# A change to a kernel

A Trainium2 kernel in Tile for eight cores. Each change is traced through the code before it is run; then its result is given, and at the end why.

## The inputs

From the reference program:

~~~python
kernel_name = 'mk_prb_d1_jaxref_r4_26b9dd'
~~~

The reference program's inputs, by name, type and shape, before any split over the cores:

~~~text
L0_attn_x: bfloat16 [2, 2048, 256]
L0_attn_context: bfloat16 [2, 512, 256]
L0_attn_Wqkvu: bfloat16 [1024, 256]
L0_attn_bqkvu: bfloat16 [1024]
L0_attn_Wout: bfloat16 [256, 256]
L0_attn_bout: bfloat16 [256]
L0_attn_theta: bfloat16 [16, 1, 16]
L0_attn_ln_w: bfloat16 [256]
L0_attn_ln_b: bfloat16 [256]
L0_ffn_W_r: bfloat16 [256, 256]
L0_ffn_W_k: bfloat16 [256, 256]
L0_ffn_W_v: bfloat16 [256, 256]
L0_ffn_mu_r: bfloat16 [256]
L0_ffn_mu_k: bfloat16 [256]
~~~

## The kernel

This version passes the check below.

~~~python
import math
import ml_dtypes
import numpy as np
import concourse.bass as bass
from concourse import mybir
from concourse.libnrt import PhysicalAddress, get_dma_mask_from_physical, logical_to_physical_core_id
F32 = mybir.dt.float32
BF = mybir.dt.bfloat16
AF = mybir.ActivationFunctionType
OP = mybir.AluOpType
ET = mybir.EngineType
CORES = ("core_a", "core_b", "hbm")
NC = 8
EPS = 1e-5
TWO_PI = 6.283185
MAGIC = 12582912.0
def input_shard_spec():
    return {
        "L0_attn_x": (None, CORES, None),
        "L0_attn_Wout": (CORES, None),
        "L0_ffn_W_r": (CORES, None),
        "L0_ffn_W_k": (CORES, None),
        "L0_ffn_W_v": (CORES, None),
    }
def _consts():
    p = np.arange(128)
    c = np.zeros((128, 100), np.float32)
    for core in range(1, NC):
        c[:, core * 8 + core - 1] = 1.0
    c[:, 64:68] = (p[:, None] // 32 == np.arange(4)[None, :])
    c[:, 68:100] = ((p[:, None] // 16) % 2 == (np.arange(32)[None, :] // 16))
    return c
def _turns():
    w = np.arange(2048, dtype=np.float64) / (2.0 * math.pi)
    rows = []
    for _ in range(3):
        piece = w.astype(ml_dtypes.bfloat16)
        rows.append(piece)
        w = w - piece.astype(np.float64)
    return np.stack(rows)
def kernel(tc, ins, outs):
    nc = tc.nc
    nc.scalar.preload_act_table_set("silu_and_others")
    cdram = nc.inline_tensor(_consts(), name="cst_f32")
    pdram = nc.inline_tensor(_turns(), name="turns_bf")
    with tc.sbuf_pool(name="cp", bufs=1) as cp, tc.psum_pool(name="ps", bufs=8) as pp, tc.manual_schedule():
        _body(tc, nc, cp, pp, ins, outs[0], cdram, pdram)
def _body(tc, nc, cp, pp, ins, out, cdram, pdram):
    x = ins["L0_attn_x"]
    bq = ins["L0_attn_bqkvu"]
    def psum(dt=F32):
        return pp.tile([128, 512 if dt == F32 else 1024], dt, name="ps", tag="ps")
    def sb(shape, dt, name):
        return cp.tile(shape, dt, name=name)
    xs = [sb([128, 2, 256], BF, f"x{b}") for b in range(2)]
    wkv = sb([128, 4, 256], BF, "wkv")
    wqu = sb([128, 4, 256], BF, "wqu")
    wb = sb([128, 256], BF, "wb")
    cst = sb([128, 100], F32, "cst")
    turns = sb([3, 2048], BF, "turns")
    theta3 = sb([3, 256], BF, "theta3")
    mur = sb([4, 128], BF, "mur")
    pvr = sb([12, 128], BF, "pvr")
    bkr = sb([1, 256], BF, "bkr")
    bvb = sb([128, 256], BF, "bvb")
    boutb = sb([128, 256], BF, "boutb")
    W = ins["L0_attn_Wqkvu"]
    D = nc.sync.dma_start
    D(out=xs[0][:], in_=x[0].rearrange("(t p) d -> p t d", p=128))
    D(out=theta3[:], in_=ins["L0_attn_theta"][:, :, :].flatten().unsqueeze(0).broadcast_to([3, 256]))
    D(out=turns[:], in_=pdram[:, :])
    D(out=xs[1][:], in_=x[1].rearrange("(t p) d -> p t d", p=128))
    D(out=wkv[:], in_=W[256:768, :].rearrange("(r p) d -> p r d", p=128))
    D(out=boutb[:], in_=ins["L0_attn_bout"][:].unsqueeze(0).broadcast_to([128, 256]))
    D(out=bkr[:], in_=bq[256:512].unsqueeze(0))
    D(out=wb[96:128, :], in_=ins["L0_ffn_W_v"][:, :])
    D(out=bvb[:], in_=bq[512:768].unsqueeze(0).broadcast_to([128, 256]))
    D(out=wqu[:, 0:2, :], in_=W[0:256, :].rearrange("(r p) d -> p r d", p=128))
    D(out=wqu[:, 2:4, :], in_=W[768:1024, :].rearrange("(r p) d -> p r d", p=128))
    for i, n in enumerate(("L0_ffn_mu_r", "L0_ffn_mu_k")):
        D(out=mur[2 * i:2 + 2 * i, :], in_=ins[n][:].rearrange("(c p) -> c p", p=128))
    D(out=cst[:], in_=cdram[:, :])
    D(out=pvr[0:8, :], in_=bq[:].rearrange("(c p) -> c p", p=128))
    for i, n in enumerate(("L0_attn_ln_w", "L0_attn_ln_b")):
        D(out=pvr[8 + 2 * i:10 + 2 * i, :], in_=ins[n][:].rearrange("(c p) -> c p", p=128))
    zed = sb([128, 512], BF, "zed")
    nc.vector.memset(zed[:], 0.0)
    ones = sb([1, 128], BF, "ones")
    nc.vector.memset(ones[:], 1.0)
    mhalf = sb([128, 2], F32, "mhalf")
    nc.vector.memset(mhalf[:], -0.5)
    halfpi = sb([128, 1], F32, "halfpi")
    nc.vector.memset(halfpi[:], math.pi / 2)
    magic = sb([128, 1], F32, "magic")
    nc.vector.memset(magic[:], MAGIC)
    ident = sb([128, 128], BF, "ident")
    def fill(n, cols=512):
        w = psum()
        for _ in range(n):
            nc.tensor.matmul(w[:, 0:cols], zed[:, 0:128], zed[:, 0:cols], start=True, stop=True)
    fill(3)
    pid_pe = nc.tensor.partition_id()
    fill(2)
    mask4 = cst[:, 64:68]
    mask2 = cst[:, 68:100]
    wkvT = sb([128, 2, 4, 128], BF, "wkvT")
    wquT = sb([128, 2, 4, 128], BF, "wquT")
    wtb = sb([128, 8, 2, 4, 32], BF, "wtb")
    sall = [sb([128, 8, 130], BF, f"sall{b}") for b in range(2)]
    pieces = [(0, 0, 0, 64), (0, 0, 64, 64), (0, 1, 0, 128), (1, 0, 0, 128), (1, 1, 0, 64), (1, 1, 64, 64)]
    ybig = [sb([pc[3], 7, 256], BF, f"ybig{i}") for i, pc in enumerate(pieces)]
    ym = [sb([128, 2, 256], BF, f"ym{b}") for b in range(2)]
    xnT = [sb([128, 2, 258], BF, f"xnT{b}") for b in range(2)]
    WO, RV, KV, WV = 0, 1, 2, 3
    with tc.collective(
        replica_groups=[list(range(NC))],
        shared_outs=[wtb[:], sall[0][:], sall[1][:]] + [y[:] for y in ybig],
        sems=9,
    ) as cc:
        nc.gpsimd.memset(ident[:], 0.0)
        nc.gpsimd.affine_select(out=ident[:], in_=ident[:], compare_op=OP.not_equal, fill=1.0, base=0, pattern=[[-1, 128]], channel_multiplier=1)
        for i, n in enumerate(("L0_attn_Wout", "L0_ffn_W_r", "L0_ffn_W_k")):
            nc.gpsimd.dma_start(out=wb[32 * i:32 * i + 32, :], in_=ins[n][:, :])
        V, A, P, T = nc.vector, nc.scalar, nc.gpsimd, nc.tensor
        yT = sb([128, 512], F32, "yT")
        ns = sb([128, 512], F32, "ns")
        ab = sb([128, 512], F32, "ab")
        tab = sb([128, 2, 2, 256], BF, "tab")
        tabT = sb([128, 2, 2, 256], BF, "tabT")
        pturn = psum()
        for t in range(2):
            T.matmul(pturn[:, 256 * t:256 * t + 256], turns[:, bass.ds(pid_pe * 256 + 128 * t, 128)], theta3[:], start=True, stop=True)
        A.activation(yT[:], pturn[:], AF.Identity, bias=magic[:])
        def w_t(src, rs=range(4)):
            pw = psum(BF)
            for r in rs:
                for c in range(2):
                    T.transpose(pw[:, 512 * c + 128 * r:512 * c + 128 * r + 128], src[:, r, 128 * c:128 * c + 128], ident[:])
            return pw
        mv1 = [sb([128, 2, 2], F32, f"mv{b}") for b in range(2)]
        rs1 = [sb([128, 2], F32, f"rs{b}") for b in range(2)]
        def stats_a(st, src):
            for t in range(2):
                V.bn_stats(st[:, t, :], src[t])
        def stats_b(st, mv, ve, rs, between=None):
            for t in range(2):
                V.bn_aggr(mv[:, t, :], st[:, t, :])
                if between:
                    next(between)
            V.tensor_scalar(ve[:], mv[:, :, 1], EPS, None, OP.add)
            P.tensor_tensor(rs[:], ve[:], mhalf[:], OP.pow)
        st1 = [sb([128, 2, 6], F32, f"st{b}") for b in range(2)]
        ve1 = [sb([128, 2], F32, f"ve{b}") for b in range(2)]
        def ln_stats_a(b):
            stats_a(st1[b], [xs[b][:, t, :] for t in range(2)])
        def ln_stats_b(b):
            stats_b(st1[b], mv1[b], ve1[b], rs1[b])
        xnl = [sb([128, 2, 256], BF, f"xn{b}") for b in range(2)]
        def ln_apply(b):
            for t in range(2):
                V.tensor_scalar(xnl[b][:, t, :], xs[b][:, t, :], mv1[b][:, t, 0:1], rs1[b][:, t:t + 1], OP.subtract, OP.mult)
        def transposes4(dst, src):
            for t in range(2):
                for c in range(2):
                    T.transpose(dst[:, c, 128 * t:128 * t + 128], src(t, c), ident[:])
        def x_t(b):
            pt = psum(BF)
            ptv = pt[:, 0:512].rearrange("p (c n) -> p c n", c=2)
            transposes4(ptv, lambda t, c: xnl[b][:, t, 128 * c:128 * c + 128])
            return ptv
        sk = [sb([128, 2, 256], BF, f"sk{b}") for b in range(2)]
        vt = [sb([128, 2, 256], BF, f"vt{b}") for b in range(2)]
        kp = [sb([128, 2, 2, 256], BF, f"kp{b}") for b in range(2)]
        msgS = [sb([128, 130], BF, f"msgS{b}") for b in range(2)]
        def kv_bias():
            pks = [psum(), psum()]
            for pk in pks:
                T.matmul(pk[:, 0:256], ones[:], bkr[:], start=True, stop=False)
            return pks, psum()
        def kv_mm(b, pk):
            pks, pv_ = pk
            def lhs(t, c):
                return xnT[b][:, c, 2 + 128 * t:130 + 128 * t]
            for t in range(2):
                for c in range(2):
                    T.matmul(pv_[:, 256 * t:256 * t + 256], lhs(t, c), wkvT[:, c, 2:4, :], start=(c == 0), stop=(c == 1))
            for t in range(2):
                for c in range(2):
                    T.matmul(pks[t][:, 0:256], lhs(t, c), wkvT[:, c, 0:2, :], start=False, stop=(c == 1))
        def kv_act(b, t, pk):
            A.activation(sk[b][:, t, :], pk[0][t][:, 0:256], AF.Silu)
        def kv_v(b, pk):
            V.tensor_tensor(vt[b][:], pk[1][:].rearrange("p (t n) -> p t n", t=2), bvb[:].unsqueeze(1).broadcast_to([128, 2, 256]), OP.add)
        def kv_rot(b, t):
            V.tensor_tensor(kp[b][:, :, t, :], sk[b][:, t, :].unsqueeze(1).broadcast_to([128, 2, 256]), tab[:, :, t, :], OP.mult)
        def s_mm(b):
            pS = psum()
            pSv = pS[:, 0:128].rearrange("p (q n) -> p q n", q=4)
            for t in range(2):
                for q in range(4):
                    c, g = q // 2, q % 2
                    for j in range(4):
                        o = 128 * c + 32 * j
                        T.matmul(
                            pSv[32 * j:32 * j + 32, q, :], kp[b][:, g, t, o:o + 32], vt[b][:, t, o:o + 32],
                            start=(t == 0 and q == 0), stop=(t == 1), skip_group_check=True, tile_position=(0, 32 * j),
                        )
            return pSv
        def s_msg(b, pSv):
            V.tensor_tensor(msgS[b][:, 0:128].rearrange("p (q n) -> p q n", q=4), pSv, mask2.unsqueeze(1).broadcast_to([128, 4, 32]), OP.mult)
        def s_send(b):
            cc.remote_dma_broadcast_einops(sall[b][:], msgS[b][:], remote_sem=cc.sems[1 + b], repeat="R p n -> S p R n")
            cc.wait_inc(cc.sems[1 + b], 16, acquire=[sall[b][:]])
        def proj_t(b, r0):
            ps = [psum(), psum()]
            for m in range(2):
                for c in range(2):
                    T.matmul(ps[m][:, 0:256], wquT[:, c, r0 + m, :], xnT[b][:, c, 2:258], start=(c == 0), stop=(c == 1))
            return ps
        qs = [sb([128, 2, 256], BF, f"qs{b}") for b in range(2)]
        qp = [sb([128, 2, 2, 256], BF, f"qp{b}") for b in range(2)]
        ut = [sb([128, 2, 256], BF, f"ut{b}") for b in range(2)]
        wow = sb([128, 2, 256], BF, "wow")
        wob = sb([128, 2, 256], BF, "wob")
        def q_act(b, ps):
            for m in range(2):
                A.activation(qs[b][:, m, :], ps[m][:, 0:256], AF.Silu, bias=pv[:, m:m + 1])
        def u_act(b, ps):
            for m in range(2):
                A.activation(ut[b][:, m, :], ps[m][:, 0:256], AF.Identity, bias=pv[:, 6 + m:7 + m])
        def wout_scale(i, dst, cs=(0, 1)):
            for c in cs:
                P.tensor_scalar(dst[:, c, :].rearrange("p (r n) -> p r n", r=8), wtb[:, :, c, WO, :], pv[:, 8 + 2 * i + c:9 + 2 * i + c], 1.0, OP.mult, OP.mult)
        dx = [sb([128, 2, 256], BF, f"dx{b}") for b in range(2)]
        mx = [[sb([128, 2, 256], BF, f"mx{b}{w}") for w in range(2)] for b in range(2)]
        mix = [[sb([128, 2, 256], BF, f"mix{b}{w}") for w in range(2)] for b in range(2)]
        def shift_diff(eng, b):
            eng.tensor_tensor(dx[b][:, :, 1:256], xnT[b][:, :, 3:258], xnT[b][:, :, 2:257], OP.subtract)
        def shift_mul(eng, b, w, cs=(0, 1)):
            for c in cs:
                if eng is A:
                    eng.activation(mx[b][w][:, c, 1:256], dx[b][:, c, 1:256], AF.Copy, scale=mu[:, w, c:c + 1])
                elif eng is P:
                    eng.tensor_scalar(mx[b][w][:, c, 1:256], dx[b][:, c, 1:256], mu[:, w, c:c + 1], 1.0, OP.mult, OP.mult)
                else:
                    eng.tensor_scalar(mx[b][w][:, c, 1:256], dx[b][:, c, 1:256], mu[:, w, c:c + 1], None, OP.mult)
        def shift_add(eng, b, w):
            eng.tensor_tensor(mix[b][w][:, :, 1:256], mx[b][w][:, :, 1:256], xnT[b][:, :, 2:257], OP.add)
        def boundary(b):
            tmp = sb([128, 2, 8], F32, f"btmp{b}")
            xp = sb([128, 2], F32, f"xp{b}")
            d0 = sb([128, 2], F32, f"d0{b}")
            m0 = sb([128, 2, 2], F32, f"m0{b}")
            V.tensor_tensor(tmp[:], sall[b][:, :, 128:130].rearrange("p r c -> p c r"), prevm[:].unsqueeze(1).broadcast_to([128, 2, 8]), OP.mult)
            yield
            V.tensor_reduce(xp[:], tmp[:], mybir.AxisListType.X, OP.add)
            yield
            V.tensor_tensor(d0[:], xnT[b][:, :, 2], xp[:], OP.subtract)
            yield
            V.tensor_tensor(m0[:], mu[:], d0[:].unsqueeze(1).broadcast_to([128, 2, 2]), OP.mult)
            yield
            for w in range(2):
                V.tensor_tensor(mix[b][w][:, :, 0], m0[:, w], xp[:], OP.add)
            yield
        def ffn_r(b):
            pr = psum()
            for t in range(2):
                for c in range(2):
                    T.matmul(pr[:, 256 * t:256 * t + 256], mix[b][0][:, c, 128 * t:128 * t + 128], wtb[:, :, c, RV, :], start=(c == 0), stop=(c == 1))
            return pr
        def ffn_k(b):
            pk = psum()
            for m in range(2):
                for c in range(2):
                    for j in range(4):
                        T.matmul(pk[32 * j:32 * j + 32, 256 * m:256 * m + 256], wtb[:, 4 * m + j, c, KV, :], mix[b][1][:, c, :], start=(c == 0), stop=(c == 1), skip_group_check=True, tile_position=(0, 32 * j))
            return pk
        kr = [sb([128, 512], BF, f"kr{b}") for b in range(2)]
        k2 = [sb([128, 2, 256], BF, f"k2{b}") for b in range(2)]
        rt = [sb([128, 512], BF, f"rt{b}") for b in range(2)]
        f = [sb([128, 512], F32, f"f{b}") for b in range(2)]
        def ffn_v(b):
            pw = psum()
            for t in range(2):
                for c in range(2):
                    T.matmul(pw[:, 256 * t:256 * t + 256], k2[b][:, c, 128 * t:128 * t + 128], wtb[:, :, c, WV, :], start=(c == 0), stop=(c == 1))
            return pw
        def s_sum(b):
            ps = psum()
            for r in range(8):
                T.matmul(ps[:, 0:128], ident[:], sall[b][:, r, 0:128], start=(r == 0), stop=(r == 7))
            return ps
        Dd = [sb([128, 4, 4, 32], BF, f"D{b}") for b in range(2)]
        def expand(b, ps):
            V.tensor_tensor(
                Dd[b][:], ps[:, 0:128].rearrange("p (q n) -> p q n", q=4).unsqueeze(2).broadcast_to([128, 4, 4, 32]),
                mask4.unsqueeze(1).unsqueeze(3).broadcast_to([128, 4, 4, 32]), OP.mult)
        def out_mm(b):
            pos = []
            for t in range(2):
                po = psum()
                for c in range(2):
                    for g in range(2):
                        T.matmul(po[:, 128 * c:128 * c + 128], qp[b][:, g, c, 128 * t:128 * t + 128], Dd[b][:, 2 * c + g].rearrange("p j n -> p (j n)"), start=(g == 0), stop=(g == 1))
                pos.append(po)
            return pos
        mv2 = [sb([128, 2, 2], F32, f"mv2{b}") for b in range(2)]
        rs2 = [sb([128, 2], F32, f"rs2{b}") for b in range(2)]
        on = [sb([128, 2, 256], BF, f"on{b}") for b in range(2)]
        z = [sb([128, 2, 256], BF, f"z{b}") for b in range(2)]
        def out_stats(b, pos, between=None):
            st = sb([128, 2, 6], F32, f"st2{b}")
            stats_a(st, [po[:, 0:256] for po in pos])
            if between:
                next(between)
            stats_b(st, mv2[b], sb([128, 2], F32, f"ve2{b}"), rs2[b], between)
        nmr = [sb([128, 2], F32, f"nmr{b}") for b in range(2)]
        def out_shift(b, ts):
            for t in ts:
                V.tensor_scalar(nmr[b][:, t:t + 1], mv2[b][:, t, 0:1], rs2[b][:, t:t + 1], -1.0, OP.mult, OP.mult)
        def out_norm(b, t, pos, eng):
            if eng is A:
                A.activation(on[b][:, t, :], pos[t][:, 0:256], AF.Identity, scale=rs2[b][:, t:t + 1], bias=nmr[b][:, t:t + 1])
            else:
                V.tensor_scalar(on[b][:, t, :], pos[t][:, 0:256], mv2[b][:, t, 0:1], rs2[b][:, t:t + 1], OP.subtract, OP.mult)
        def out_t(b, ts):
            pt = psum(BF)
            for t in ts:
                for c in range(2):
                    T.transpose(pt[:, 256 * t + 128 * c:256 * t + 128 * c + 128], on[b][:, t, 128 * c:128 * c + 128], ident[:])
            return pt
        def out_gate(b, t, pt):
            V.tensor_tensor(z[b][:, :, 128 * t:128 * t + 128], pt[:, 256 * t:256 * t + 256].rearrange("p (c n) -> p c n", c=2), ut[b][:, :, 128 * t:128 * t + 128], OP.mult)
        xb = [sb([128, 2, 256], BF, f"xb{b}") for b in range(2)]
        def x_bias(b):
            P.tensor_tensor(xb[b][:], xs[b][:], boutb[:].unsqueeze(1).broadcast_to([128, 2, 256]), OP.add)
        def residual_x(b, ts):
            pz = psum()
            sl = slice(256 * ts[0], 256 * ts[-1] + 256)
            T.matmul(pz[:, sl], ident[:], xb[b][:].rearrange("p t n -> p (t n)")[:, sl], start=True, stop=False, skip_group_check=True)
            return pz
        def residual_u(b, ts, pz):
            for t in ts:
                for c in range(2):
                    T.matmul(pz[:, 256 * t:256 * t + 256], ut[b][:, c, 128 * t:128 * t + 128], wob[:, c, :], start=False, stop=False, skip_group_check=True)
        def out_proj(b, t, pz):
            for c in range(2):
                T.matmul(pz[:, 256 * t:256 * t + 256], z[b][:, c, 128 * t:128 * t + 128], wow[:, c, :], start=False, stop=(c == 1), skip_group_check=True)
        def result(b, t, pz):
            V.tensor_tensor(ym[b][:, t, :], pz[:, 256 * t:256 * t + 256], f[b][:, 256 * t:256 * t + 256], OP.add)
        def square(b):
            A.activation(k2[b][:].rearrange("p c n -> p (c n)"), kr[b][:], AF.Square)
        def ffn_f(b, pw, t):
            sl = slice(256 * t, 256 * t + 256)
            V.scalar_tensor_tensor(f[b][:, sl], rt[b][:, sl], 1.0, pw[:, sl], OP.add, OP.mult)
        def send():
            for arm in tc.SwitchCoreId([ET.Pool, ET.SP], n=512):
                r = arm.logical % 8
                first = arm.logical - r
                phys = [logical_to_physical_core_id(first + k, arm.node_id_4, trn_type="TRN2") for k in range(8)]
                pa = PhysicalAddress.from_phys(phys[0])
                masks = [get_dma_mask_from_physical(p, phys[0]) for p in phys]
                total = sum(bin(m).count("1") for m in masks[1:])
                if r:
                    for i, (b, t, p0, n) in enumerate(pieces):
                        cc.remote_dma(ybig[i][:, r - 1, :], ym[b][p0:p0 + n, t, :], remote_sem=cc.sems[3 + i], pid=pa.pnc, routing_id=pa.rid, dma_engine_mask=masks[r])
                else:
                    rows = [out[b].rearrange("(r t p) d -> t p r d", p=128, t=2) for b in range(2)]
                    for i, (b, t, p0, n) in enumerate(pieces):
                        if i in (0, 4):
                            nc.sync.dma_start(out=out[b, 0:256].rearrange("(t p) d -> p t d", p=128), in_=ym[b][:])
                        cc.wait_inc(cc.sems[3 + i], total, acquire=[ybig[i][:]])
                        nc.sync.dma_start(out=rows[b][t, p0:p0 + n, 1:8], in_=ybig[i][:])
        pv = sb([128, 12], F32, "pv")
        mu = sb([128, 2, 2], F32, "mu")
        msgB = sb([128, 2, 4, 32], BF, "msgB")
        prevm = sb([128, 8], F32, "prevm")
        def xn1(t):
            V.tensor_scalar(xnl[1][:, t, :], xs[1][:, t, :], mv1[1][:, t, 0:1], rs1[1][:, t:t + 1], OP.subtract, OP.mult)
        ln_stats_a(0)
        ln_stats_b(0)
        ln_stats_a(1)
        pid_pool = P.partition_id()
        x_bias(0)
        fill(2)
        pwv = w_t(wkv, (2, 3))
        pwk = w_t(wkv, (0, 1))
        ln_apply(0)
        V.scalar_tensor_tensor(ns[:], yT[:], MAGIC, pturn[:], OP.subtract, OP.subtract)
        def wkv_half(copy, r, p):
            copy(wkvT[:, :, r:r + 2, :], p[:].rearrange("p (c r n) -> p c r n", c=2, r=4)[:, :, r:r + 2, :])
        wkv_half(A.copy, 2, pwv)
        wkv_half(A.copy, 0, pwk)
        ptx = x_t(0)
        pB = psum(BF)
        for c in range(2):
            T.transpose(pB[:, 128 * c:128 * c + 128], wb[:, 128 * c:128 * c + 128], ident[:])
        pBv = pB[:, 0:256].rearrange("p (c w n) -> p c w n", c=2, w=4)
        pkb = kv_bias()
        V.bn_aggr(mv1[1][:, 0, :], st1[1][:, 0, :])
        V.tensor_copy(xnT[0][:, :, 2:258], ptx)
        V.bn_aggr(mv1[1][:, 1, :], st1[1][:, 1, :])
        V.tensor_scalar(ab[:].bitcast(mybir.dt.uint32), ns[:].bitcast(mybir.dt.uint32), 0x7FFFFFFF, None, OP.bitwise_and)
        V.tensor_scalar(ve1[1][:], mv1[1][:, :, 1], EPS, None, OP.add)
        P.tensor_tensor(rs1[1][:], ve1[1][:], mhalf[:], OP.pow)
        V.tensor_copy(msgB[:], pBv)
        cc.remote_dma_broadcast_einops(wtb[:], msgB[:], remote_sem=cc.sems[0], repeat="R p c w n -> S p R c w n")
        cc.wait_inc(cc.sems[0], 16, acquire=[wtb[:]])
        shift_diff(P, 0)
        A.activation(tab[:, 1].rearrange("p t n -> p (t n)"), ns[:], AF.Sin, scale=-TWO_PI)
        kv_mm(0, pkb)
        A.activation(tab[:, 0].rearrange("p t n -> p (t n)"), ab[:], AF.Sin, scale=-TWO_PI, bias=halfpi[:])
        kv_act(0, 0, pkb)
        kv_act(0, 1, pkb)
        P.tensor_copy(prevm[:], cst[:, bass.ds(pid_pool * 8, 8)])
        x_bias(1)
        pw2 = w_t(wqu)
        pt2 = psum(BF)
        for g in (1, 0):
            ptv = pt2[:, 512 * g:512 * g + 512].rearrange("p (c n) -> p c n", c=2)
            transposes4(ptv, lambda t, c: tab[:, g, t, 128 * c:128 * c + 128])
        pM = psum(BF)
        T.transpose(pM[:, 0:4], mur[:, :], ident[0:4, 0:4])
        A.copy(msgS[0][:, 128:130], xnT[0][:, :, 257])
        kv_v(0, pkb)
        xn1(0)
        kv_rot(0, 0)
        kv_rot(0, 1)
        A.copy(mu[:], pM[:, 0:4].rearrange("p (w c) -> p w c", w=2))
        A.copy(wquT[:].rearrange("p c r n -> p (c r n)"), pw2[:])
        pS = s_mm(0)
        xn1(1)
        s_msg(0, pS)
        s_send(0)
        shift_mul(P, 0, 1)
        shift_add(P, 0, 1)
        ptx = x_t(1)
        A.copy(tabT[:].rearrange("p g c n -> p (g c n)"), pt2[:])
        pkb = kv_bias()
        V.tensor_copy(xnT[1][:, :, 2:258], ptx)
        kv_mm(1, pkb)
        shift_diff(V, 1)
        pP = psum(BF)
        T.transpose(pP[:, 0:12], pvr[:, :], ident[0:12, 0:12])
        pq = proj_t(0, 0)
        A.copy(msgS[1][:, 128:130], xnT[1][:, :, 257])
        kv_act(1, 0, pkb)
        kv_act(1, 1, pkb)
        A.copy(pv[:], pP[:, 0:12])
        q_act(0, pq)
        bd0 = boundary(0)
        kv_v(1, pkb)
        kv_rot(1, 0)
        next(bd0)
        kv_rot(1, 1)
        next(bd0)
        wout_scale(1, wob, (0,))
        P.tensor_tensor(qp[0][:, 0], qs[0][:], tabT[:, 0], OP.mult)
        psum0 = s_sum(0)
        pS = s_mm(1)
        shift_mul(V, 1, 1, (0,))
        next(bd0)
        expand(0, psum0)
        pu = proj_t(0, 2)
        s_msg(1, pS)
        s_send(1)
        wout_scale(1, wob, (1,))
        shift_mul(P, 0, 0)
        u_act(0, pu)
        next(bd0)
        V.tensor_tensor(qp[0][:, 1], qs[0][:], tabT[:, 1], OP.mult)
        next(bd0)
        pq = proj_t(1, 0)
        pos = out_mm(0)
        q_act(1, pq)
        pu1 = proj_t(1, 2)
        u_act(1, pu1)
        pkf = ffn_k(0)
        A.activation(kr[0][:], pkf[:], AF.Relu, scale=math.sqrt(0.5))
        square(0)
        psum1 = s_sum(1)
        bd1 = boundary(1)
        st2 = [sb([128, 2, 6], F32, f"st2{b}") for b in range(2)]
        ve2 = [sb([128, 2], F32, f"ve2{b}") for b in range(2)]
        def aggr(b, t):
            V.bn_aggr(mv2[b][:, t, :], st2[b][:, t, :])
        def rstd(b):
            V.tensor_scalar(ve2[b][:], mv2[b][:, :, 1], EPS, None, OP.add)
            P.tensor_tensor(rs2[b][:], ve2[b][:], mhalf[:], OP.pow)
        shift_mul(V, 1, 1, (1,))
        stats_a(st2[0], [po[:, 0:256] for po in pos])
        aggr(0, 0)
        shift_add(V, 1, 1)
        aggr(0, 1)
        wout_scale(0, wow, (0,))
        next(bd1)
        rstd(0)
        shift_add(V, 0, 0)
        next(bd1)
        V.tensor_tensor(qp[1][:], qs[1][:].unsqueeze(1).broadcast_to([128, 2, 2, 256]), tabT[:], OP.mult)
        next(bd1)
        out_shift(0, (0, 1))
        expand(1, psum1)
        next(bd1)
        wout_scale(0, wow, (1,))
        shift_mul(P, 1, 0)
        shift_add(P, 1, 0)
        pr = ffn_r(0)
        pz = [residual_x(0, (0,)), residual_x(0, (1,))]
        out_norm(0, 0, pos, A)
        out_norm(0, 1, pos, A)
        A.activation(rt[0][:], pr[:], AF.Tanh, scale=0.5)
        pw = ffn_v(0)
        pt0 = out_t(0, (0,))
        pos1 = out_mm(1)
        pt1 = out_t(0, (1,))
        residual_u(0, (0,), pz[0])
        next(bd1)
        out_gate(0, 0, pt0)
        V.bn_stats(st2[1][:, 0, :], pos1[0][:, 0:256])
        out_gate(0, 1, pt1)
        V.bn_stats(st2[1][:, 1, :], pos1[1][:, 0:256])
        out_proj(0, 0, pz[0])
        pkf = ffn_k(1)
        A.activation(kr[1][:], pkf[:], AF.Relu, scale=math.sqrt(0.5))
        square(1)
        residual_u(0, (1,), pz[1])
        out_proj(0, 1, pz[1])
        aggr(1, 0)
        aggr(1, 1)
        ffn_f(0, pw, 0)
        rstd(1)
        result(0, 0, pz[0])
        ffn_f(0, pw, 1)
        result(0, 1, pz[1])
        out_shift(1, (1,))
        pr = ffn_r(1)
        A.activation(rt[1][:], pr[:], AF.Tanh, scale=0.5)
        pz0 = residual_x(1, (0,))
        pz1 = residual_x(1, (1,))
        pw = ffn_v(1)
        out_norm(1, 0, pos1, V)
        out_norm(1, 1, pos1, A)
        residual_u(1, (0,), pz0)
        pt0 = out_t(1, (0,))
        pt1 = out_t(1, (1,))
        ffn_f(1, pw, 0)
        out_gate(1, 0, pt0)
        out_gate(1, 1, pt1)
        out_proj(1, 0, pz0)
        residual_u(1, (1,), pz1)
        out_proj(1, 1, pz1)
        ffn_f(1, pw, 1)
        result(1, 0, pz0)
        result(1, 1, pz1)
        send()
~~~

## The check

Each version is built for the chip and then run in the instruction-level simulator with its race detector on. The run must end, and the outputs must be finite and agree with the reference within bounds. A version can fail by a data race, a semaphore race, a deadlock, NaN or inf, wrong values, a read of memory that it has not written, or a refusal by the build. The simulator fills memory that was never written with NaN and refuses most reads of bytes that still belong to an earlier tile. Tile gives a tile its slot at its first write; tiles of one tag take their slots in the order in which the code first writes them, while other ready work may be reordered; a deadlock over slots is found when the kernel is built.

## Change 1, to the kernel above

~~~diff
--- before.py
+++ after.py
@@ -107,7 +107,7 @@
     wquT = sb([128, 2, 4, 128], BF, "wquT")
     wtb = sb([128, 8, 2, 4, 32], BF, "wtb")
     sall = [sb([128, 8, 130], BF, f"sall{b}") for b in range(2)]
-    pieces = [(0, 0, 0, 64), (0, 0, 64, 64), (0, 1, 0, 128), (1, 0, 0, 128), (1, 1, 0, 64), (1, 1, 64, 64)]
+    pieces = [(0, 0, 0, 64), (0, 0, 64, 64), (0, 1, 0, 128)] + [(1, t, 64 * h, 64) for t in range(2) for h in range(2)]
     ybig = [sb([pc[3], 7, 256], BF, f"ybig{i}") for i, pc in enumerate(pieces)]
     ym = [sb([128, 2, 256], BF, f"ym{b}") for b in range(2)]
     xnT = [sb([128, 2, 258], BF, f"xnT{b}") for b in range(2)]
@@ -115,7 +115,7 @@
     with tc.collective(
         replica_groups=[list(range(NC))],
         shared_outs=[wtb[:], sall[0][:], sall[1][:]] + [y[:] for y in ybig],
-        sems=9,
+        sems=10,
     ) as cc:
         nc.gpsimd.memset(ident[:], 0.0)
         nc.gpsimd.affine_select(out=ident[:], in_=ident[:], compare_op=OP.not_equal, fill=1.0, base=0, pattern=[[-1, 128]], channel_multiplier=1)
@@ -367,7 +367,7 @@
                 else:
                     rows = [out[b].rearrange("(r t p) d -> t p r d", p=128, t=2) for b in range(2)]
                     for i, (b, t, p0, n) in enumerate(pieces):
-                        if i in (0, 4):
+                        if i in (0, 3):
                             nc.sync.dma_start(out=out[b, 0:256].rearrange("(t p) d -> p t d", p=128), in_=ym[b][:])
                         cc.wait_inc(cc.sems[3 + i], total, acquire=[ybig[i][:]])
                         nc.sync.dma_start(out=rows[b][t, p0:p0 + n, 1:8], in_=ybig[i][:])
@@ -514,6 +514,9 @@
         pt0 = out_t(0, (0,))
         pos1 = out_mm(1)
         pt1 = out_t(0, (1,))
+        pkf = ffn_k(1)
+        A.activation(kr[1][:], pkf[:], AF.Relu, scale=math.sqrt(0.5))
+        square(1)
         residual_u(0, (0,), pz[0])
         next(bd1)
         out_gate(0, 0, pt0)
@@ -521,9 +524,6 @@
         out_gate(0, 1, pt1)
         V.bn_stats(st2[1][:, 1, :], pos1[1][:, 0:256])
         out_proj(0, 0, pz[0])
-        pkf = ffn_k(1)
-        A.activation(kr[1][:], pkf[:], AF.Relu, scale=math.sqrt(0.5))
-        square(1)
         residual_u(0, (1,), pz[1])
         out_proj(0, 1, pz[1])
         aggr(1, 0)
@@ -532,25 +532,25 @@
         rstd(1)
         result(0, 0, pz[0])
         ffn_f(0, pw, 1)
-        result(0, 1, pz[1])
         out_shift(1, (1,))
         pr = ffn_r(1)
         A.activation(rt[1][:], pr[:], AF.Tanh, scale=0.5)
+        pw = ffn_v(1)
         pz0 = residual_x(1, (0,))
+        out_norm(1, 0, pos1, V)
+        result(0, 1, pz[1])
         pz1 = residual_x(1, (1,))
-        pw = ffn_v(1)
-        out_norm(1, 0, pos1, V)
         out_norm(1, 1, pos1, A)
+        pt0 = out_t(1, (0,))
         residual_u(1, (0,), pz0)
-        pt0 = out_t(1, (0,))
         pt1 = out_t(1, (1,))
+        out_gate(1, 0, pt0)
         ffn_f(1, pw, 0)
-        out_gate(1, 0, pt0)
         out_gate(1, 1, pt1)
         out_proj(1, 0, pz0)
         residual_u(1, (1,), pz1)
         out_proj(1, 1, pz1)
+        result(1, 0, pz0)
         ffn_f(1, pw, 1)
-        result(1, 0, pz0)
         result(1, 1, pz1)
         send()
~~~

### Trace

1. The diff in order.
   - `pieces`: batch 1 becomes four 64-row pieces, so seven `ybig` tiles.
   - `sems` goes from 9 to 10.
   - The sender's local store moves from indices `(0, 4)` to `(0, 3)`.
   - `ffn_k(1)`, the `Relu` into `kr[1]` and `square(1)` move up, to just after `pt1 = out_t(0, (1,))`. They touch tag `ps`, `wtb`, `mix[1][1]`, `kr[1]` and `k2[1]`.
   - In the tail `result(0, 1, pz[1])`, `ffn_v(1)`, `out_norm(1, 0, ...)`, `out_t(1, (0,))`, `out_gate(1, 0, ...)` and `result(1, 0, pz0)` change places.

2. Pieces. The comprehension gives (1,0,0,64), (1,0,64,64), (1,1,0,64), (1,1,64,64) at indices 3 to 6. Each `ybig[i]` is `[64, 7, 256]`, and `ym[b][p0:p0 + n, t, :]` is 64 rows by 256, which matches `ybig[i][:, r - 1, :]` with r - 1 from 0 to 6. Rows 0..127 of both t are covered once. `shared_outs` is built from the same list. The extra tile costs 3584 bytes per partition, a small growth.

3. Semaphores. Index 0 serves `wtb`, indices 1 and 2 serve `sall`, and `cc.sems[3 + i]` ends at 3 + 6 = 9. Ten semaphores give indices 0..9, so the last one exists. Each piece has its own semaphore, and sender and receiver both use `3 + i`.

4. Is the local store still issued once per batch? `i in (0, 3)` meets b = 0 and then b = 1, because index 3 is now the first batch-1 piece. It reads all of `ym[1]`; both `result(1, 0, ...)` and `result(1, 1, ...)` precede `send()` in the code. Index 4 would also have been batch 1, but it is not in `(0, 3)`, so nothing is stored twice.

5. PSUM slots at the moved `ffn_k(1)`. `pos` is released by the two `out_norm(0, ...)` calls and `pr` by the `Tanh`. Still live are `pz[0]`, `pz[1]`, `pw`, `pt0`, two of `pos1` and `pt1`, seven tiles. `pkf` is the eighth, and `bufs=8`. Its reader, the `Relu`, follows on ScalarE and waits for nothing further down. The slots suffice.

6. Slots in the tail. At `pr = ffn_r(1)` the live tiles are `pz[1]` and two `pos1`, so `pr` makes four. After the `Tanh`, `ffn_v(1)` makes four and `pz0` five. `result(0, 1, pz[1])` frees one before `pz1`. `out_norm` then frees `pos1` before `pt0` and `pt1`. The count stays under eight.

7. Are names rebound too early? `pw = ffn_v(1)` follows `ffn_f(0, pw, 1)`, and `result(0, 1, ...)` uses `pz[1]` and `f[0]`, not `pw`. The new `pt0` is bound after `out_gate(0, 0, pt0)`. `f[1]` half 0 is written by `ffn_f(1, pw, 0)` before `result(1, 0, pz0)`. These names hold.

8. Who writes what the moved `ffn_k(1)` reads? Its moving operand is `mix[b][1][:, c, :]`, all 256 columns. `shift_add(V, 1, 1)` writes only `mix[b][w][:, :, 1:256]`. Column 0 comes only from `V.tensor_tensor(mix[b][w][:, :, 0], m0[:, w], xp[:], OP.add)` in `boundary`.

9. Has `bd1` reached that line? By its yields, the first `next` emits `tmp`, the second `xp`, the third `d0`, the fourth `m0` and the fifth the two column-0 writes. The code advances `bd1` after `wout_scale(0, wow, (0,))`, after `shift_add(V, 0, 0)`, after the `qp[1]` product and after `expand(1, psum1)`, which is four. The fifth stands after `residual_u(0, (0,), pz[0])`. The changed code calls `ffn_k(1)` before that `residual_u`, hence before the fifth `next(bd1)`. For contrast, all five `next(bd0)` precede `ffn_k(0)`.

10. Does any order rescue the read? Dependencies follow the traced order, so the late column-0 write becomes a write after this read and waits for it; no race results. `mix[1][1]` has its own name in a `bufs=1` pool, and nothing else fills its column 0. The first matmul of `ffn_k(1)` (m = 0, c = 0, j = 0) therefore takes 128 elements, one per partition, that were never written. The simulator holds NaN there.

11. Weighing. The pieces, the semaphores and the slots close. The unwritten column is read on every schedule, before any output exists. The forecast is a read of never-written memory at the moved `ffn_k(1)`.

Verdict before the run: it reads memory that it has not written, or goes out of bounds (chance of passing: 3 in 100).

### Result

The version read memory that it had not written, or went out of bounds.

~~~text
concourse.bass_interp.WorkerFailure: Worker process crashed during simulation: 1 (exit code 1), 2 (exit code 1), 3 (exit code 1), 4 (exit code 1), 5 (exit code 1), 6 (exit code 1), 7 (exit code 1), 8 (exit code 1)
Worker 1 raised RuntimeError: Attempt to read data for sbuf tensor mix11_223 (id: 81) accessed memory that's partially uninitialized
(The other workers' errors are in this exception's `raised`, and on stderr.)
~~~

## Trying a fix

Steps 8 to 10 found it: `mix11_223` in Worker 1's message is `mix[1][1]`, read by the early `ffn_k(1)` before the fifth `next(bd1)`. That advance must precede the moved `ffn_k(1)`; moving it, rather than adding one, keeps five advances and the new position.

~~~diff
--- before.py
+++ after.py
@@ -515,9 +515,9 @@
         pos1 = out_mm(1)
         pt1 = out_t(0, (1,))
+        next(bd1)
         pkf = ffn_k(1)
         A.activation(kr[1][:], pkf[:], AF.Relu, scale=math.sqrt(0.5))
         square(1)
         residual_u(0, (0,), pz[0])
-        next(bd1)
         out_gate(0, 0, pt0)
         V.bn_stats(st2[1][:, 0, :], pos1[0][:, 0:256])
~~~

Column 0 of both `mix[1]` tiles is now written before `ffn_k(1)`, and its tensor dependency orders the read. VectorE keeps its instruction order, since no VectorE work lay between the two places. `pkf` is still the eighth PSUM tile, with its slot freed by earlier ScalarE reads. The remaining risk is a fault in the seven-piece send or the reordered tail that the crash hid; both close on reading. Chance of passing: 93 in 100.

The patched version passed the check.

The run confirms that column 0 of `mix[1][1]` is written before the moved `ffn_k(1)` reads it, and that the seven pieces and the reordered tail pass in the simulator; the patched version was not run on a chip. The patch cures the fault and gives up no part of the change. The one order it adds, the matmuls of `ffn_k(1)` after the column-0 write, is the one the data needs.

## Why change 1 failed

Tile orders accesses as the code traces them, so it protects a late write from an earlier read but cannot supply the data first. The original kernel was safe because `ffn_k(1)` followed the fifth `next(bd1)`.

A chip would be harmed (not run): the matmul would take whatever bytes SBUF held. Through `kr[1]`, `k2[1]` and `ffn_v(1)` they would spoil batch 1's first row of each core's block of 256.

The trace in hindsight. The forecast was right. Step 9 decided it, by counting four advances of `bd1` before the moved `ffn_k(1)` against five yields; step 8 supplied the sole writer of column 0. The recounts hold: seven pieces, semaphores 0 to 9, 3584 more bytes per partition, seven live PSUM tiles and `pkf` as the eighth. One label is false: step 1 calls the local store the sender's, but the `else:` arm that holds it runs on the core with `r` equal to 0, which is the receiver; nothing in the forecast rests on that word. The patched version keeps the seven pieces, ten semaphores and tail order, so its pass also supports steps 2 to 7 in the simulator.

To carry over. When a consumer is moved up in a kernel that spreads work over a Python generator, count the `next()` calls before its new place and check that the yield writing each part of its operand, boundary columns included, has already been reached.
